# DLRM tower with a two-layer CIN in raw Bass: ordering of the Gram-matrix DMAs on the sync queue against the prep data that shares their SBUF buffer

A Trainium2 kernel in raw Bass, reviewed for correctness before it was run.

## The reference

~~~python
import numpy as np
import jax
import jax.numpy as jnp
def _softmax(x, axis=-1):
    return jax.nn.softmax(x, axis=axis)
def _gelu(x):
    return jax.nn.gelu(x, approximate=True)
def _silu(x):
    return jax.nn.silu(x)
def _sigmoid(x):
    return jax.nn.sigmoid(x)
def _layernorm(x, axis=-1, eps=1e-05):
    m = jnp.mean(x, axis=axis, keepdims=True)
    v = jnp.var(x, axis=axis, keepdims=True)
    return (x - m) / jnp.sqrt(v + eps)
def _scatter_add(tgt, idx, src, axis=0):
    return tgt.at[idx].add(src)
def _segment_sum(src, seg, n):
    return jax.ops.segment_sum(src, seg, n)
kernel_name = 'mk_dlrm_tower_d1_rec_r8_67a9bd'
def setup_inputs(seed: int=0):
    np.random.seed(seed)
    _w = jnp.asarray
    def _rec_inputs():
        import jax
        import jax.numpy as jnp
        _tk = jax.random.key(seed)
        dense_ctx = jax.random.normal(jax.random.fold_in(_tk, 190), (512, 16), jnp.float32)
        ids = jnp.stack([jax.random.randint(jax.random.fold_in(_tk, 200 + f), (512,), 0, v, jnp.int32) for f, v in enumerate([1250, 1000, 12500, 12500, 125000, 1000, 125000, 12500, 125000, 1000, 1250, 12500, 12500, 1000, 1000, 125000, 125000, 1250, 125000, 1000, 12500, 1250, 12500, 12500, 1250, 1000])], axis=1)
        tbl_0 = 0.05 * jax.random.normal(jax.random.fold_in(_tk, 500 + 0), (1250, 32), jnp.float32)
        tbl_1 = 0.05 * jax.random.normal(jax.random.fold_in(_tk, 500 + 1), (1000, 32), jnp.float32)
        tbl_2 = 0.05 * jax.random.normal(jax.random.fold_in(_tk, 500 + 2), (12500, 32), jnp.float32)
        tbl_3 = 0.05 * jax.random.normal(jax.random.fold_in(_tk, 500 + 3), (12500, 32), jnp.float32)
        tbl_4 = 0.05 * jax.random.normal(jax.random.fold_in(_tk, 500 + 4), (125000, 32), jnp.float32)
        tbl_5 = 0.05 * jax.random.normal(jax.random.fold_in(_tk, 500 + 5), (1000, 32), jnp.float32)
        tbl_6 = 0.05 * jax.random.normal(jax.random.fold_in(_tk, 500 + 6), (125000, 32), jnp.float32)
        tbl_7 = 0.05 * jax.random.normal(jax.random.fold_in(_tk, 500 + 7), (12500, 32), jnp.float32)
        tbl_8 = 0.05 * jax.random.normal(jax.random.fold_in(_tk, 500 + 8), (125000, 32), jnp.float32)
        tbl_9 = 0.05 * jax.random.normal(jax.random.fold_in(_tk, 500 + 9), (1000, 32), jnp.float32)
        tbl_10 = 0.05 * jax.random.normal(jax.random.fold_in(_tk, 500 + 10), (1250, 32), jnp.float32)
        tbl_11 = 0.05 * jax.random.normal(jax.random.fold_in(_tk, 500 + 11), (12500, 32), jnp.float32)
        tbl_12 = 0.05 * jax.random.normal(jax.random.fold_in(_tk, 500 + 12), (12500, 32), jnp.float32)
        tbl_13 = 0.05 * jax.random.normal(jax.random.fold_in(_tk, 500 + 13), (1000, 32), jnp.float32)
        tbl_14 = 0.05 * jax.random.normal(jax.random.fold_in(_tk, 500 + 14), (1000, 32), jnp.float32)
        tbl_15 = 0.05 * jax.random.normal(jax.random.fold_in(_tk, 500 + 15), (125000, 32), jnp.float32)
        tbl_16 = 0.05 * jax.random.normal(jax.random.fold_in(_tk, 500 + 16), (125000, 32), jnp.float32)
        tbl_17 = 0.05 * jax.random.normal(jax.random.fold_in(_tk, 500 + 17), (1250, 32), jnp.float32)
        tbl_18 = 0.05 * jax.random.normal(jax.random.fold_in(_tk, 500 + 18), (125000, 32), jnp.float32)
        tbl_19 = 0.05 * jax.random.normal(jax.random.fold_in(_tk, 500 + 19), (1000, 32), jnp.float32)
        tbl_20 = 0.05 * jax.random.normal(jax.random.fold_in(_tk, 500 + 20), (12500, 32), jnp.float32)
        tbl_21 = 0.05 * jax.random.normal(jax.random.fold_in(_tk, 500 + 21), (1250, 32), jnp.float32)
        tbl_22 = 0.05 * jax.random.normal(jax.random.fold_in(_tk, 500 + 22), (12500, 32), jnp.float32)
        tbl_23 = 0.05 * jax.random.normal(jax.random.fold_in(_tk, 500 + 23), (12500, 32), jnp.float32)
        tbl_24 = 0.05 * jax.random.normal(jax.random.fold_in(_tk, 500 + 24), (1250, 32), jnp.float32)
        tbl_25 = 0.05 * jax.random.normal(jax.random.fold_in(_tk, 500 + 25), (1000, 32), jnp.float32)
        _rk = jax.random.fold_in(_tk, 7)
        W_top1 = 0.0606339 * jax.random.normal(jax.random.fold_in(_tk, 801), (272, 512), jnp.float32)
        W_top2 = 0.0441942 * jax.random.normal(jax.random.fold_in(_tk, 802), (512, 256), jnp.float32)
        W_top3 = 0.0625 * jax.random.normal(jax.random.fold_in(_tk, 803), (256, 1), jnp.float32)
        b_top1 = jnp.zeros((512,), jnp.float32)
        b_top2 = jnp.zeros((256,), jnp.float32)
        return (dense_ctx, ids, tbl_0, tbl_1, tbl_2, tbl_3, tbl_4, tbl_5, tbl_6, tbl_7, tbl_8, tbl_9, tbl_10, tbl_11, tbl_12, tbl_13, tbl_14, tbl_15, tbl_16, tbl_17, tbl_18, tbl_19, tbl_20, tbl_21, tbl_22, tbl_23, tbl_24, tbl_25, W_top1, b_top1, W_top2, b_top2, W_top3)
    dense_ctx, ids, tbl_0, tbl_1, tbl_2, tbl_3, tbl_4, tbl_5, tbl_6, tbl_7, tbl_8, tbl_9, tbl_10, tbl_11, tbl_12, tbl_13, tbl_14, tbl_15, tbl_16, tbl_17, tbl_18, tbl_19, tbl_20, tbl_21, tbl_22, tbl_23, tbl_24, tbl_25, W_top1, b_top1, W_top2, b_top2, W_top3 = _rec_inputs()
    def _L0_rec_setup():
        import jax, jax.numpy as jnp
        import numpy as np
        M_FIELDS = 26
        H1 = 128
        H2 = 128
        BATCH = 256
        EMB_K = 32
        def _cin_layer(x_prev, x0, W, b):
            return jnp.einsum('bik,bjk,hij->bhk', x_prev, x0, W) + b[None, :, None]
        key = jax.random.key(seed)
        k0, k1, k2, k3, k4 = jax.random.split(key, 5)
        inputs = jax.random.normal(k0, (BATCH, M_FIELDS, EMB_K), dtype=jnp.float32)
        W1 = jax.random.normal(k1, (H1, M_FIELDS, M_FIELDS), dtype=jnp.float32) * 0.05
        b1 = jax.random.normal(k2, (H1,), dtype=jnp.float32) * 0.05
        W2 = jax.random.normal(k3, (H2, H1, M_FIELDS), dtype=jnp.float32) * 0.05
        b2 = jax.random.normal(k4, (H2,), dtype=jnp.float32) * 0.05
        return {'inputs': inputs, 'W1': W1, 'b1': b1, 'W2': W2, 'b2': b2}
    _L0_rec_all = _L0_rec_setup()
    _L0_rec_in = {k: v for k, v in _L0_rec_all.items() if k in ('W1', 'b1', 'W2', 'b2')}
    del _L0_rec_all
    return {'dense_ctx': dense_ctx, 'ids': ids, 'tbl_0': tbl_0, 'tbl_1': tbl_1, 'tbl_2': tbl_2, 'tbl_3': tbl_3, 'tbl_4': tbl_4, 'tbl_5': tbl_5, 'tbl_6': tbl_6, 'tbl_7': tbl_7, 'tbl_8': tbl_8, 'tbl_9': tbl_9, 'tbl_10': tbl_10, 'tbl_11': tbl_11, 'tbl_12': tbl_12, 'tbl_13': tbl_13, 'tbl_14': tbl_14, 'tbl_15': tbl_15, 'tbl_16': tbl_16, 'tbl_17': tbl_17, 'tbl_18': tbl_18, 'tbl_19': tbl_19, 'tbl_20': tbl_20, 'tbl_21': tbl_21, 'tbl_22': tbl_22, 'tbl_23': tbl_23, 'tbl_24': tbl_24, 'tbl_25': tbl_25, 'W_top1': W_top1, 'b_top1': b_top1, 'W_top2': W_top2, 'b_top2': b_top2, 'W_top3': W_top3, 'L0_rec_W1': _L0_rec_in['W1'], 'L0_rec_b1': _L0_rec_in['b1'], 'L0_rec_W2': _L0_rec_in['W2'], 'L0_rec_b2': _L0_rec_in['b2']}
def reference(dense_ctx, ids, tbl_0, tbl_1, tbl_2, tbl_3, tbl_4, tbl_5, tbl_6, tbl_7, tbl_8, tbl_9, tbl_10, tbl_11, tbl_12, tbl_13, tbl_14, tbl_15, tbl_16, tbl_17, tbl_18, tbl_19, tbl_20, tbl_21, tbl_22, tbl_23, tbl_24, tbl_25, W_top1, b_top1, W_top2, b_top2, W_top3, L0_rec_W1, L0_rec_b1, L0_rec_W2, L0_rec_b2):
    import jax
    import jax.numpy as jnp
    def _L0_rec_ref(inputs, W1, b1, W2, b2):
        import jax, jax.numpy as jnp
        import numpy as np
        M_FIELDS = 26
        H1 = 128
        H2 = 128
        BATCH = 256
        EMB_K = 32
        def _cin_layer(x_prev, x0, W, b):
            return jnp.einsum('bik,bjk,hij->bhk', x_prev, x0, W) + b[None, :, None]
        x1 = _cin_layer(inputs, inputs, W1, b1)
        x2 = _cin_layer(x1, inputs, W2, b2)
        res = jnp.concatenate([x1, x2], axis=1)
        return jnp.sum(res, axis=-1)
    e = jnp.stack([tbl_0[ids[:, 0]], tbl_1[ids[:, 1]], tbl_2[ids[:, 2]], tbl_3[ids[:, 3]], tbl_4[ids[:, 4]], tbl_5[ids[:, 5]], tbl_6[ids[:, 6]], tbl_7[ids[:, 7]], tbl_8[ids[:, 8]], tbl_9[ids[:, 9]], tbl_10[ids[:, 10]], tbl_11[ids[:, 11]], tbl_12[ids[:, 12]], tbl_13[ids[:, 13]], tbl_14[ids[:, 14]], tbl_15[ids[:, 15]], tbl_16[ids[:, 16]], tbl_17[ids[:, 17]], tbl_18[ids[:, 18]], tbl_19[ids[:, 19]], tbl_20[ids[:, 20]], tbl_21[ids[:, 21]], tbl_22[ids[:, 22]], tbl_23[ids[:, 23]], tbl_24[ids[:, 24]], tbl_25[ids[:, 25]]], axis=1)
    z = _L0_rec_ref(e, L0_rec_W1, L0_rec_b1, L0_rec_W2, L0_rec_b2)
    z = z.reshape(z.shape[0], -1)
    h = jnp.concatenate([z, dense_ctx], axis=1)
    h = jnp.maximum(h @ W_top1 + b_top1, 0.0)
    h = jnp.maximum(h @ W_top2 + b_top2, 0.0)
    y = h @ W_top3
    return y
_drawn_inputs = setup_inputs
def setup_inputs(seed=0):
    import zlib
    import numpy as np
    out = dict(_drawn_inputs(seed))
    spreads = {'b_top1': (0.0, 2.0), 'b_top2': (0.0, 0.8)}
    factors = {'tbl_0': 8.0,
     'tbl_1': 8.0,
     'tbl_2': 8.0,
     'tbl_3': 8.0,
     'tbl_4': 8.0,
     'tbl_5': 8.0,
     'tbl_6': 8.0,
     'tbl_7': 8.0,
     'tbl_8': 8.0,
     'tbl_9': 8.0,
     'tbl_10': 8.0,
     'tbl_11': 8.0,
     'tbl_12': 8.0,
     'tbl_13': 8.0,
     'tbl_14': 8.0,
     'tbl_15': 8.0,
     'tbl_16': 8.0,
     'tbl_17': 8.0,
     'tbl_18': 8.0,
     'tbl_19': 8.0,
     'tbl_20': 8.0,
     'tbl_21': 7.843,
     'tbl_22': 8.0,
     'tbl_23': 8.0,
     'tbl_24': 8.0,
     'tbl_25': 8.0,
     'L0_rec_W1': 7.989,
     'L0_rec_W2': 4.2,
     'dense_ctx': 5.94}
    for name, (base, spread) in spreads.items():
        noise = np.random.default_rng([zlib.crc32(name.encode()), seed]).standard_normal(out[name].shape)
        drawn = base * np.exp(spread * noise) if base else spread * noise
        out[name] = jnp.asarray(drawn.astype(out[name].dtype))
    for name, factor in factors.items():
        out[name] = (out[name] * factor).astype(out[name].dtype)
    return out
~~~

## The kernel before

This version failed with a data race:

~~~text
RaceCondition: Single-core race (core 0)
WRITE(late) without proper synchronization with prior op READ(late) which is DVE instruction #72, but this WRITE is only synchronized with DVE instructions through #58. The current op is SDMA packets on HWDGE queue of SP (qSPDynamicHW) engines 0,1,2,3,4,5,6,7,8,9,10,11,12 (#13 on engine 0).
Prior Instruction I-502 : DVE TensorTensor wait:S[chain]>=13 out=[dt.float32@late_set+98:[[10528, 128], [352, 13]]] in=[dt.float32@late_set+98:[[10528, 128], [352, 13]], dt.float32@late_set+6877:[[10528, 128], [13, 13]]] op=AluOpType.add  update:S[chain]++1
Current Instruction I-66 :  SP DMACopy wait:S[c_sb]>=16 out=[dt.float32@late_set+6688:[[10528, 26], [128, 7], [1, 128]]] in=[dt.float32@CA0_set+306176:[[3328, 26], [512, 7], [1, 128]]] queue=qSPDynamicHW mode=Copy oob_is_err=True cce_op=AluOpType.bypass single_packet=False ant_dge_precooked=False  update:S[g_in0]+=16
~~~

~~~python
import concourse.bass as bass
from concourse import mybir
from contextlib import ExitStack
def dlrm_cin_tower(nc, x, out):
    fp32 = mybir.dt.float32
    i32 = mybir.dt.int32
    ALU = mybir.AluOpType
    ACT = mybir.ActivationFunctionType
    P = 128
    B, F = x["ids"].shape
    K = x["tbl_0"].shape[1]
    H = x["L0_rec_W1"].shape[0]
    DC = x["dense_ctx"].shape[1]
    O1 = x["W_top2"].shape[0]
    O2 = x["W_top3"].shape[0]
    T = B // P
    Q = P // K
    NG = P // Q
    HF = F // 2
    OFF = HF * (HF - 1) // 2
    NP = HF + OFF
    ONE = NP
    EF = NP + 1
    MA = EF + F
    PB = MA
    NS = MA + NP
    DB = NP + 1
    DX = DB + NP
    ND = DX + HF * HF
    GP = 4
    NB = NG // GP
    RING = 4
    JG = -(-F // 4)
    W_AT_ONCE = 4
    C1, C2 = O1 // P, O2 // P
    def off(y):
        return HF + y * (y - 1) // 2
    ctx = ExitStack()
    with ctx:
        def sb(name, shape, dt=fp32):
            return ctx.enter_context(nc.sbuf_tensor(name, shape, dt))
        def sem(name):
            return ctx.enter_context(nc.semaphore(name))
        idx = sb("idx", [P, T, F], i32)
        E = sb("E", [P, T, F, K])
        late = sb("late", [P, NS * NG + 2 * JG * P + 2 * (2 + C1 + C2) * P])
        taken = [0]
        def part(n):
            taken[0] += n * P
            return late[:, taken[0] - n * P:taken[0]].rearrange("p (n b) -> p n b", b=P)
        D = late[:, 0:F * ND].rearrange("p (j n) -> p j n", n=ND)
        PT1 = late[:, 0:NS * NG].rearrange("p (s g) -> p s g", g=NG)
        taken[0] = NS * NG
        PT = [sb("PT0", [P, NS, NG]), PT1]
        BD = [sb(f"BD{i}", [P, NG, Q * F]) for i in range(2)]
        CA = [sb(f"CA{i}", [P, F, P]) for i in range(2)]
        CB = [sb(f"CB{i}", [P, F, P]) for i in range(2)]
        G4 = [part(JG) for i in range(2)]
        w1 = sb("w1", [H, F, F])
        w2 = CA[1][:, :, :].rearrange("p a b -> p (a b)").rearrange("p (m j) -> p m j", j=F)
        w2T = CB[1]
        S = sb("S", [H, ND])
        VA = sb("VA", [NP + 1, F, H])
        VB = sb("VB", [NP, F, H])
        W1G = sb("W1G", [4 * F, JG, H])
        ident = sb("ident", [P, P])
        wt1 = sb("wt1", [P, 2, O1])
        wt1d = sb("wt1d", [DC, O1])
        wt2 = sb("wt2", [P, C1, O2])
        wt3 = sb("wt3", [P, C2])
        bt1 = sb("bt1", [P, C1])
        bt2 = sb("bt2", [P, C2])
        b12 = sb("b12", [P, 2])
        b12k = sb("b12k", [P, 2])
        dn = sb("dn", [P, T, DC])
        dT = sb("dT", [DC, T, P])
        z = [part(2) for i in range(2)]
        h1 = [part(C1) for i in range(2)]
        h2 = [part(C2) for i in range(2)]
        y = sb("y", [1, T, P])
        bank = [ctx.enter_context(nc.psum_tensor(f"bank{i}", [P, 512], fp32)) for i in range(8)]
        ids_in, w1_in, w2_in, b12_in, b1_in = sem("ids_in"), sem("w1_in"), sem("w2_in"), sem("b12_in"), sem("b1_in")
        top_in, dn_in = sem("top_in"), sem("dn_in")
        gathered = [sem(f"gathered{t}") for t in range(T)]
        ident_zero, ident_ok = sem("ident_zero"), sem("ident_ok")
        s_ready = sem("s_ready")
        bd_zero = sem("bd_zero")
        prep_ps = sem("prep_ps")
        prep_sb = sem("prep_sb")
        sym_ok = sem("sym_ok")
        chain = sem("chain")
        e_ok = sem("e_ok")
        bd_ok = sem("bd_ok")
        pair_ok = sem("pair_ok")
        c_ps = sem("c_ps")
        c_sb = sem("c_sb")
        g_in = [sem(f"g_in{i}") for i in range(2)]
        f_done = sem("f_done")
        z_ok = sem("z_ok")
        l1_ps, l1_ok = sem("l1_ps"), sem("l1_ok")
        l2_ps, l2_ok = sem("l2_ps"), sem("l2_ok")
        l3_ps, y_ok, y_out = sem("l3_ps"), sem("y_ok"), sem("y_out")
        prep = ([("w2T", j) for j in range(0, F, W_AT_ONCE)] + [("d", 0)] + [("D", j) for j in range(F)]
                + [("w1", s) for s in range(0, JG, W_AT_ONCE)])
        prep_late = [("VA", j) for j in range(0, F, W_AT_ONCE)] + [("VB", j) for j in range(0, F, W_AT_ONCE)]
        N_W2T = -(-F // W_AT_ONCE)
        UNITS = 2 * NB
        def prep_bank(n):
            return bank[4 + n % RING]
        def g_rows(s):
            return min(4, F - 4 * s)
        block = ctx.enter_context(nc.Block())
        @block.sync
        def _(sp):
            sp.dma_start(idx[:, :, :], x["ids"].rearrange("(t p) f -> p t f", p=P)).then_inc(ids_in, 16)
            sp.dma_start(w2[:, :, :], x["L0_rec_W2"][:, :, :]).then_inc(w2_in, 16)
            sp.dma_start(w1[:, :, :], x["L0_rec_W1"][:, :, :]).then_inc(w1_in, 16)
            b1c = x["L0_rec_b1"].rearrange("(h o) -> h o", o=1)
            b2c = x["L0_rec_b2"].rearrange("(h o) -> h o", o=1)
            sp.dma_start(S[:, NP:NP + 1], b1c).then_inc(b1_in, 16)
            sp.dma_start(b12[:, 0:1], b1c).then_inc(b12_in, 16)
            sp.dma_start(b12[:, 1:2], b2c).then_inc(b12_in, 16)
            sp.dma_start(dn[:, :, :], x["dense_ctx"].rearrange("(t p) c -> p t c", p=P)).then_inc(dn_in, 16)
            sp.dma_start(wt1[:, :, :], x["W_top1"][0:2 * P, :].rearrange("(c p) o -> p c o", p=P)).then_inc(top_in, 16)
            sp.dma_start(wt1d[:, :], x["W_top1"][2 * P:, :]).then_inc(top_in, 16)
            sp.dma_start(wt2[:, :, :], x["W_top2"].rearrange("(p c) o -> p c o", c=C1)).then_inc(top_in, 16)
            sp.dma_start(wt3[:, :], x["W_top3"].rearrange("(p c) o -> p (c o)", c=C2)).then_inc(top_in, 16)
            sp.dma_start(bt1[:, :], x["b_top1"].rearrange("(p c) -> p c", c=C1)).then_inc(top_in, 16)
            sp.dma_start(bt2[:, :], x["b_top2"].rearrange("(p c) -> p c", c=C2)).then_inc(top_in, 16)
            for t in range(T):
                sp.wait_ge(c_sb, UNITS * (t + 1))
                if t >= 2:
                    sp.wait_ge(f_done, t - 1)
                for q in range(4):
                    n = len(range(q, F, 4))
                    sp.dma_start(G4[t % 2][q * F:(q + 1) * F, 0:n, :],
                                 CA[t % 2][EF:EF + F, q::4, :]).then_inc(g_in[t % 2], 16)
            sp.wait_ge(y_ok, T)
            sp.dma_start(out.rearrange("b o -> o b"), y[:, :, :].rearrange("o t p -> o (t p)")).then_inc(y_out, 16)
            sp.wait_ge(y_out, 16)
        @block.gpsimd
        def _(pool):
            nc.gpsimd.memset(ident[:, :], 0.0).then_inc(ident_zero, 1)
            pool.wait_ge(ident_zero, 1)
            nc.gpsimd.affine_select(out=ident[:, :], in_=ident[:, :], compare_op=ALU.not_equal, fill=1.0, base=0,
                                    pattern=[[-1, P]], channel_multiplier=1).then_inc(ident_ok, 1)
            pool.wait_ge(ids_in, 16)
            for t in range(T):
                for f in range(F):
                    pool.indirect_dma_start(
                        out=E[:, t, f, :], out_offset=None, in_=x[f"tbl_{f}"][:, :],
                        in_offset=bass.IndirectOffsetOnAxis(ap=idx[:, t, f:f + 1], axis=0)).then_inc(gathered[t], 16)
        @block.vector
        def _(dve):
            links = [0]
            def link(ins):
                links[0] += 1
                ins.then_inc(chain, 1)
                dve.wait_ge(chain, links[0])
            for i in range(2):
                last = nc.vector.memset(BD[i][:, :, :], 0.0)
            last.then_inc(bd_zero, 1)
            dve.wait_ge(w1_in, 16)
            wf = w1[:, :, :].rearrange("p i j -> p (i j)")
            for half, base in ((0, 0), (HF, DB)):
                d0 = half * (F + 1)
                nc.vector.tensor_copy(S[:, base:base + HF], wf[:, d0:d0 + (HF - 1) * (F + 1) + 1:F + 1])
                for n in range(1, HF):
                    nc.vector.tensor_tensor(S[:, base + off(n):base + off(n) + n], w1[:, half:half + n, half + n],
                                            w1[:, half + n, half:half + n], ALU.add)
            nc.vector.tensor_tensor(S[:, DX:].rearrange("p (a b) -> p a b", b=HF), w1[:, 0:HF, HF:],
                                    w1[:, HF:, 0:HF].rearrange("p b a -> p a b"), ALU.add).then_inc(s_ready, 1)
            dve.wait_ge(b12_in, 32)
            nc.vector.tensor_scalar(b12k[:, :], b12[:, :], float(K), None, ALU.mult)
            def pairs(t):
                buf = PT[t % 2]
                dve.wait_ge(gathered[t], 16 * F)
                if t == 1:
                    dve.wait_ge(prep_ps, len(prep) + len(prep_late))
                if t >= 2:
                    dve.wait_ge(c_ps, UNITS * (t - 1))
                if t < 2:
                    nc.vector.memset(buf[:, ONE, :], 1.0)
                nc.vector.transpose(buf[:, EF:EF + F, :].rearrange("p f g -> p (f g)"),
                                    E[:, t, :, :].rearrange("p f k -> p (f k)")).then_inc(e_ok, 1)
                dve.wait_ge(e_ok, t + 1)
                for half, base in ((EF, 0), (EF + HF, PB)):
                    e = buf[:, half:half + HF, :]
                    last = nc.vector.tensor_tensor(buf[:, base:base + HF, :], e, e, ALU.mult)
                    for n in range(1, HF):
                        last = nc.vector.tensor_tensor(buf[:, base + off(n):base + off(n) + n, :], e[:, 0:n, :],
                                                       e[:, n:n + 1, :].to_broadcast([P, n, NG]), ALU.mult)
                last.then_inc(pair_ok, 1)
            def symmetrize():
                dve.wait_ge(prep_sb, len(prep))
                X = D[:, :, DX:].rearrange("p j (a b) -> p j a b", b=HF)
                Df = D[:, :, :].rearrange("p j n -> p (j n)")
                for n in range(HF):
                    link(nc.vector.tensor_tensor(D[:, HF:, n], D[:, HF:, n], X[:, n, n, :], ALU.add))
                    link(nc.vector.tensor_tensor(D[:, 0:HF, DB + n], D[:, 0:HF, DB + n], X[:, HF + n, :, n], ALU.add))
                for n in range(1, HF):
                    a = D[:, HF:, off(n):off(n) + n]
                    b = D[:, 0:HF, DB + off(n):DB + off(n) + n]
                    link(nc.vector.tensor_tensor(a, a, X[:, 0:n, n, :].rearrange("p x b -> p b x"), ALU.add))
                    link(nc.vector.tensor_tensor(b, b, X[:, HF:HF + n, :, n].rearrange("p x a -> p a x"), ALU.add))
                    link(nc.vector.tensor_tensor(a, a, X[:, n, 0:n, :].rearrange("p x b -> p b x"), ALU.add))
                    link(nc.vector.tensor_tensor(b, b, X[:, HF + n, :, 0:n], ALU.add))
                nc.vector.tensor_copy(y[:, 0, 0:1], D[0:1, 0, 0:1]).then_inc(sym_ok, 1)
            def z_out(t):
                dve.wait_ge(f_done, t + 1)
                if t >= 2:
                    dve.wait_ge(l1_ps, t - 1)
                zb = bank[4 + t % 2]
                nc.vector.tensor_scalar(z[t % 2][:, 0, :], zb[:, P:2 * P], b12k[:, 0:1], None, ALU.add)
                nc.vector.tensor_scalar(z[t % 2][:, 1, :], zb[:, 0:P], b12k[:, 1:2], None, ALU.add).then_inc(z_ok, 1)
            def relu(dst, src, bias, n):
                for c in range(n):
                    last = nc.vector.tensor_scalar(dst[:, c, :], src[:, c * P:(c + 1) * P], bias[:, c:c + 1], 0.0,
                                                   ALU.add, ALU.max)
                return last
            def l1_out(t):
                dve.wait_ge(l1_ps, t + 1)
                if t >= 2:
                    dve.wait_ge(l2_ps, t - 1)
                relu(h1[t % 2], bank[6], bt1, C1).then_inc(l1_ok, 1)
            def l2_out(t):
                dve.wait_ge(l2_ps, t + 1)
                if t >= 2:
                    dve.wait_ge(l3_ps, t - 1)
                relu(h2[t % 2], bank[7], bt2, C2).then_inc(l2_ok, 1)
            def l3_out(t):
                dve.wait_ge(l3_ps, t + 1)
                nc.vector.tensor_copy(y[:, t, :], bank[7][0:1, 2 * P:3 * P]).then_inc(y_ok, 1)
            dve.wait_ge(top_in, 16 * 6)
            pairs(0)
            symmetrize()
            pairs(1)
            for t in range(2, T):
                z_out(t - 2)
                pairs(t)
                l1_out(t - 2)
                l2_out(t - 2)
                l3_out(t - 2)
            for t in range(T - 2, T):
                z_out(t)
                l1_out(t)
                l2_out(t)
                l3_out(t)
        @block.scalar
        def _(act):
            def empty(plan, first):
                for n, (kind, j) in enumerate(plan, first):
                    act.wait_ge(prep_ps, n + 1)
                    src = prep_bank(n)
                    if kind == "d":
                        dst, src = dT[:, :, :], src[0:DC, 0:T * P].rearrange("c (t p) -> c t p", p=P)
                    elif kind == "D":
                        dst, src = D[:, j, :], src[:, 0:ND]
                    else:
                        full = {"w2T": w2T, "w1": W1G, "VA": VA, "VB": VB}[kind]
                        m = min(W_AT_ONCE, full.shape[1] - j)
                        dst = full[:, j:j + m, :]
                        src = src[0:full.shape[0], 0:m * P].rearrange("p (j h) -> p j h", h=H)
                    nc.scalar.copy(dst, src).then_inc(prep_sb, 1)
            def block_diagonal(t):
                act.wait_ge(e_ok, t + 1)
                if t == 0:
                    act.wait_ge(bd_zero, 1)
                if t >= 2:
                    act.wait_ge(c_ps, UNITS * (t - 1))
                for q in range(Q):
                    rows = slice(q * K, (q + 1) * K)
                    last = nc.scalar.copy(BD[t % 2][rows, :, q * F:(q + 1) * F],
                                          PT[t % 2][rows, EF:EF + F, :].rearrange("p f g -> p g f"))
                last.then_inc(bd_ok, 1)
            def moments(t):
                if t >= 2:
                    act.wait_ge(f_done, t - 1)
                    act.wait_ge(g_in[t % 2], 64 * (t // 2))
                for n in range(UNITS):
                    u = UNITS * t + n
                    act.wait_ge(c_ps, u + 1)
                    C, rows = ((CA, MA), (CB, NP))[n % 2]
                    g0 = (n // 2) * GP
                    dst = C[t % 2][0:rows, :, :].rearrange("s j (q g) -> s g q j", q=Q)[:, g0:g0 + GP, :, :]
                    src = bank[u % RING][0:rows, 0:GP * Q * F].rearrange("s (g q j) -> s g q j", g=GP, q=Q)
                    for g in range(GP):
                        last = nc.scalar.copy(dst[:, g, :, :], src[:, g, :, :])
                    last.then_inc(c_sb, 1)
            empty(prep, 0)
            for t in range(T):
                block_diagonal(t)
                moments(t)
                if t == 0:
                    empty(prep_late, len(prep))
        @block.tensor
        def _(pe):
            def fill(plan, first):
                for n, (kind, j) in enumerate(plan, first):
                    if n >= RING:
                        pe.wait_ge(prep_sb, n - RING + 1)
                    ps = prep_bank(n)
                    if kind == "w2T":
                        for i in range(j, min(j + W_AT_ONCE, F)):
                            last = nc.tensor.transpose(ps[:, (i - j) * P:(i - j + 1) * P], w2[:, :, i], ident[:, :])
                    elif kind == "d":
                        pe.wait_ge(dn_in, 16)
                        for t in range(T):
                            last = nc.tensor.transpose(ps[0:DC, t * P:(t + 1) * P], dn[:, t, :], ident[:, :])
                    elif kind == "D":
                        if j == 0:
                            pe.wait_ge(prep_sb, N_W2T)
                            pe.wait_ge(s_ready, 1)
                            pe.wait_ge(b1_in, 16)
                        last = nc.tensor.matmul(ps[:, 0:ND], w2T[:, j, :], S[:, :], start=True, stop=True)
                    elif kind == "w1":
                        for s in range(j, min(j + W_AT_ONCE, JG)):
                            k = g_rows(s) * F
                            src = w1[:, :, :].rearrange("h i j -> h (i j)")[:, 4 * s * F:4 * s * F + k]
                            last = nc.tensor.transpose(ps[0:k, (s - j) * P:(s - j + 1) * P], src, ident[:, :])
                    else:
                        lo, m = {"VA": (0, NP + 1), "VB": (DB, NP)}[kind]
                        for i in range(j, min(j + W_AT_ONCE, F)):
                            last = nc.tensor.transpose(ps[0:m, (i - j) * P:(i - j + 1) * P], D[:, i, lo:lo + m],
                                                       ident[:, :])
                    last.then_inc(prep_ps, 1)
            def moments(t):
                pe.wait_ge(pair_ok, t + 1)
                pe.wait_ge(bd_ok, t + 1)
                for n in range(UNITS):
                    u = UNITS * t + n
                    if u >= RING:
                        pe.wait_ge(c_sb, u - RING + 1)
                    lo, m = ((0, MA), (PB, NP))[n % 2]
                    for i in range(GP):
                        g = (n // 2) * GP + i
                        last = nc.tensor.matmul(bank[u % RING][0:m, i * Q * F:(i + 1) * Q * F],
                                                PT[t % 2][:, lo:lo + m, g], BD[t % 2][:, g, :], start=True, stop=True)
                    last.then_inc(c_ps, 1)
            def final(t):
                pe.wait_ge(c_sb, UNITS * (t + 1))
                if t == 0:
                    pe.wait_ge(prep_sb, len(prep) + len(prep_late))
                if t >= 2:
                    pe.wait_ge(z_ok, t - 1)
                zb = bank[4 + t % 2]
                for j in range(F):
                    nc.tensor.matmul(zb[:, 0:P], VA[:, j, :], CA[t % 2][0:NP + 1, j, :], start=(j == 0), stop=False)
                    nc.tensor.matmul(zb[:, 0:P], VB[:, j, :], CB[t % 2][0:NP, j, :], start=False, stop=(j == F - 1))
                pe.wait_ge(g_in[t % 2], 64 * (t // 2 + 1))
                for s in range(JG):
                    k = g_rows(s) * F
                    last = nc.tensor.matmul(zb[:, P:2 * P], W1G[0:k, s, :], G4[t % 2][0:k, s, :],
                                            start=(s == 0), stop=(s == JG - 1))
                last.then_inc(f_done, 1)
            def layer1(t):
                pe.wait_ge(z_ok, t + 1)
                if t == 0:
                    pe.wait_ge(top_in, 16 * 6)
                if t >= 1:
                    pe.wait_ge(l1_ok, t)
                for c in range(C1):
                    dst = bank[6][:, c * P:(c + 1) * P]
                    for i in range(2):
                        nc.tensor.matmul(dst, wt1[:, i, c::C1], z[t % 2][:, i, :], start=(i == 0), stop=False)
                    last = nc.tensor.matmul(dst, wt1d[:, c::C1], dT[:, t, :], start=False, stop=True)
                last.then_inc(l1_ps, 1)
            def layer2(t):
                pe.wait_ge(l1_ok, t + 1)
                if t >= 1:
                    pe.wait_ge(l2_ok, t)
                for c in range(C2):
                    for i in range(C1):
                        last = nc.tensor.matmul(bank[7][:, c * P:(c + 1) * P], wt2[:, i, c::C2], h1[t % 2][:, i, :],
                                                start=(i == 0), stop=(i == C1 - 1))
                last.then_inc(l2_ps, 1)
            def layer3(t):
                pe.wait_ge(l2_ok, t + 1)
                if t >= 1:
                    pe.wait_ge(y_ok, t)
                for i in range(C2):
                    last = nc.tensor.matmul(bank[7][0:1, 2 * P:3 * P], wt3[:, i:i + 1], h2[t % 2][:, i, :],
                                            start=(i == 0), stop=(i == C2 - 1))
                last.then_inc(l3_ps, 1)
            pe.wait_ge(ident_ok, 1)
            pe.wait_ge(w2_in, 16)
            pe.wait_ge(w1_in, 16)
            fill(prep, 0)
            moments(0)
            pe.wait_ge(sym_ok, 1)
            fill(prep_late, len(prep))
            for t in range(1, T):
                final(t - 1)
                if t >= 2:
                    layer1(t - 2)
                moments(t)
                if t >= 2:
                    layer2(t - 2)
                    layer3(t - 2)
            layer1(T - 2)
            final(T - 1)
            layer2(T - 2)
            layer3(T - 2)
            layer1(T - 1)
            layer2(T - 1)
            layer3(T - 1)
def kernel(**inputs):
    import numpy as _np
    import concourse.bacc as _bacc
    from concourse import mybir as _mybir
    from concourse.bass_utils import run_bass_kernel_spmd as _run
    nc = _bacc.Bacc("TRN2", target_bir_lowering=False, num_devices=1)
    arrays, args = {}, {}
    for name in inputs:
        a = _np.ascontiguousarray(inputs[name])
        arrays[f"in_{name}_dram"] = a
        args[name] = nc.dram_tensor(f"in_{name}_dram", a.shape, _mybir.dt.from_np(a.dtype), kind="ExternalInput").ap()
    rows = inputs["ids"].shape[0]
    out = nc.dram_tensor("out_0_dram", (rows, 1), _mybir.dt.float32, kind="ExternalOutput").ap()
    dlrm_cin_tower(nc, args, out)
    r = _run(nc, [arrays], core_ids=[0])
    return r.results[0]["out_0_dram"]
~~~

## The change

The kernel gathers 26 embeddings per sample and forms same-half pair products. It contracts them against the fields into third-order moments on TensorE, then applies weights folded once from W1 and W2, followed by a three-layer MLP. To fit SBUF, the folded weights `D` share the buffer `late` with the second pair tile, both Gram tiles `G4`, and the MLP activations, which are needed only after `D` has been consumed. The change makes the sync engine wait, before its first Gram copy, until TensorE has finished every prep transpose, so that `D` is dead before `G4` lands on it.

~~~diff
--- before.py
+++ after.py
@@ -128,8 +128,10 @@
             sp.dma_start(bt1[:, :], x["b_top1"].rearrange("(p c) -> p c", c=C1)).then_inc(top_in, 16)
             sp.dma_start(bt2[:, :], x["b_top2"].rearrange("(p c) -> p c", c=C2)).then_inc(top_in, 16)
             for t in range(T):
                 sp.wait_ge(c_sb, UNITS * (t + 1))
+                if t == 0:
+                    sp.wait_ge(prep_ps, len(prep) + len(prep_late))
                 if t >= 2:
                     sp.wait_ge(f_done, t - 1)
                 for q in range(4):
                     n = len(range(q, F, 4))
~~~

## The check

The check is the build for the chip, then a run in the instruction-level simulator with its race detector on. The run must end, and the outputs must be finite and agree with the reference within bounds. The ways it can end:

A. it passes
B. a data race: two accesses to the same memory (SBUF, PSUM or DRAM) that nothing orders, a PSUM bank conflict among them
C. a semaphore race: a wait that different increments can meet, or an increment or clear that is not ordered with a wait and can change what the wait sees
D. deadlock or hang: instructions wait on each other for ever, whether the build finds the cycle, the simulator stops, or the run times out
E. NaN or inf turns up in an output or on the way
F. wrong values: finite, but they differ from the reference by more than the check allows
G. a read of memory that was never written or still holds another tile's data, or an access out of bounds
H. the build refuses the kernel: no space, an operand or instruction that the hardware rules do not allow, or a check of the builder such as low-precision accumulation
I. the chip stops the program with an error

## The review, before the run

Constants: T=4, NP=91, MA=118, NS=209, ND=352, UNITS=16, JG=7. `prep` has 7+1+26+2=36 entries and `prep_late` has 7+7=14, so the new wait is `prep_ps` >= 50.

**`late` aliasing (highest risk).** `D` covers columns 0..9152. PT1 is 0..6688, G4[0] 6688..7584, G4[1] 7584..8480, z 8480..8992, and h1[0] 8992..9504. Everything but h1[1] and h2 overlaps `D`.
- `D` is written by ACT in `empty(prep)`. DVE updates it after `dve.wait_ge(prep_sb, len(prep))`. PE reads it in `fill(prep_late)` after `pe.wait_ge(sym_ok, 1)`.
- `sym_ok` is on a copy issued after the last `link` wait, so it covers every symmetrize access.
- The 50th `prep_ps` therefore follows all ACT writes, DVE accesses and PE reads of `D`. With the new wait, the first G4 DMA follows them too, including DVE #72 in the old report.
- Trips t=1..3 have no such wait, but the same SP stream has already passed it, which covers G4[1].
- PT1, z and h1 are written by DVE after its own 50-count wait in `pairs(1)`.

**Can the new wait hang?** The 14 late fills need `sym_ok` and `prep_sb` up to 46. ACT empties them after `moments(0)`, which needs nothing that SP issues behind the new wait. PE first needs SP's G4 copies in `final(0)`, after the fills. No cycle.

The remaining PE order is final(1), layer1(0), moments(2), layer2/3(0), final(2), layer1(1), moments(3), layer2/3(1), layer1(2), final(3), and so on. DVE's z_out, pairs, l1, l2, l3 order always finds its producer earlier in that order. `pairs(2)` needs c_ps 16 and `pairs(3)` needs 32, both already reached.

**G4 and CA reuse.** Four DMAs per trip add 64 to `g_in[t%2]`, and PE waits for 64*(t//2+1), the full count. The t=2 copies wait for `f_done` >= 1, and `final(0)` had itself waited for g_in[0] at 64, so counts of two trips cannot mix. ACT rewrites CA[0] only after `f_done` >= 1 and g_in[0] >= 64. For t=3 the values are 2 and 64.

**w2 in CA[1], w2T in CB[1].** ACT overwrites them in `moments(1)`, after seeing all 36 first `prep_ps` counts, which cover PE's reads.

**PSUM.** Moments use banks 0–3 with the `c_sb` ring. Prep uses 4–7, and `final(0)` waits for prep_sb 50 before reusing them. Banks 4/5 are released by `z_ok`, and bank 6 by `l1_ok`. In bank 7, `layer2(t+1)` waits for an `l1_ok` that DVE issues after `l3_out(t)`. In `zb`, the second group's `start` comes after the first group has ended. The Trainium skill's PSUM page says it clears bits, not data, so columns 0:P survive.

**Uninitialised reads.** For s=6, q=0 and 1 have n=7, and `final` reads only 52 rows, so G4 is fully written there. ACT copies 104 rows of the last W1 transpose, where rows 52..103 are stale but written earlier. W1G's stale rows are unused. All 209 PT1 rows are written, ONE included.

**Algebra.** off(12)+12=91. Each cross triple (a,b,j) goes to pair (a,j) with e_b or pair (b,j) with e_a, and the diagonal gets one term. W1G row a*26+j matches G4 row q*26+j with field 4s+q. The strided MLP weights match the `(p c)` biases. Column 91 carries b1, and `b12k` adds 32*b. All is fp32, with no division or exp.

**Space.** About 212,000 bytes per partition fits under the limit of about 208 KiB, and the change allocates nothing.

The place deserving least trust is the `late` overlay, since its order rests on transitive waits through sym_ok and prep_ps rather than on a direct one. Each alias closes.

A 89%, B 4%, C 1%, D 1%, E 0.5%, F 3%, G 0.5%, H 0.5%, I 0.5%.
Forecast: A.

## The result

The version passed the check.

## Why

**What the two runs decide.** The earlier version failed on the buffer `late`, and the only difference here is a two-line wait. This version passed. That decides that the wait closes the reported race and that no other fault stopped the run.

**The old race.** The DMA in the report writes `late` at column 6688, which is `G4[0]` with q=0. Its only wait was `c_sb` >= 16.

DVE issues 30 instructions before `pairs(0)`: two memsets, 27 for `S` and one for `b12k`. `pairs(0)` adds 28, so #58 is its last one, which carries `pair_ok`. This is exactly how far the report says SP was synchronized.

`symmetrize()` starts at #59, and #72 is its 14th, which fits `wait:S[chain]>=13`. It reads `late` from column 6877 = 19*352 + 189. That is field 19 of `D`, inside `G4[0]` (6688..7584). The first moments need `pairs(0)` but not `symmetrize()`, so `c_sb` could reach 16 with `D` still in use.

**The new order.** The added line is `sp.wait_ge(prep_ps, len(prep) + len(prep_late))`, which is 36 + 14 = 50.
- PE passes `pe.wait_ge(sym_ok, 1)` before any late fill, so counts 37 to 50 follow `symmetrize()`.
- `sym_ok` sits on a copy issued after the last `link`, and each `link` waits for its own instruction. Every DVE access in `symmetrize()` has then finished.
- DVE entered `symmetrize()` only after `dve.wait_ge(prep_sb, len(prep))`, so ACT's writes of `D` are done.
- Count 50 is raised by PE's last transpose out of `D`, so PE's reads are done.

**Why `t == 0` suffices.** For t=1, `c_sb` must pass 16. That needs `moments(1)` on PE, which needs `pair_ok` at 2. DVE raises it only after its own `prep_ps` wait in `pairs(1)`. Later trips were thus ordered by the data flow already, and SP has also passed the new wait.

**Why it does not hang.** In PE's code `fill(prep_late, len(prep))` stands ahead of `final(0)`, the first place that waits for `g_in`. ACT empties the late fills after `moments(0)`. None of this needs a G4 copy.

**Slips that would have broken it** (not run):
- Waiting for `len(prep)` only: 36 is reached before `moments(0)` on PE, so the wait would add nothing and the same race would remain.
- Waiting for `sym_ok` alone: DVE would be ordered, but PE's VA and VB transposes would still read `D` under the DMA.
- The wait placed ahead of the input loads on SP: prep could not start without `w2` and `w1`, and the kernel would hang.

**Reuse of G4.** Four DMAs add 64 to `g_in[t % 2]`. SP issues the t=2 set only after `f_done` >= 1, and `final(0)` had waited for 64, so counts of two trips cannot mix.

**Not settled.** The runs do not show the numeric margin. They also do not show whether the earlier version held further faults behind its first report, other than that the check reported none here.

## On a chip

The pass shows simulator order and values only; nothing shown ran on a chip. The Trainium skill's DMA page says that a HWDGE copy on fewer than 16 engines raises part of its semaphore at once, and that only the full count means the data has landed. By the code each `g_in` wait asks for the full 64 of every trip it covers, but timing and numeric error on silicon stay open.

## The review in hindsight

The forecast was right. The deciding step was to take the 50th `prep_ps` back through `sym_ok` and `link` to every user of `D`: ACT's writes, DVE's updates and PE's reads. The second was the hang check, which placed the late fills ahead of the first `g_in` wait on PE.

Two things were left thin. The review named DVE #72 without counting to it, although 30 + 28 = 58 and the 14th `link` explain the old report exactly and show which wait was missing. For t=1 to 3 it relied on SP having passed the new wait. That is true, but those trips are also ordered through `pairs(1)` and `pair_ok`, which explains why the guard need cover only the first trip. Neither gap changes the result.

## What to carry to other kernels

When a buffer is laid over another that dies early, list every engine that still touches the old data, and check that the new writer's wait follows every one of them, not just the producer of the new data. Here the data wait `c_sb` >= 16 was met while the old tenant was still being read, and a wait on the last reader's final count, which itself follows the accesses of the other engines, cured it. When adding such a wait, check in code order that nothing it waits for needs the waiter's own later work.
